# A change to a kernel

A Trainium2 kernel in raw Bass. Each change is traced through the code before it is run; then its result is given, and at the end why.

## The inputs

From the reference program:

~~~python
kernel_name = 'mk_prb_d2_jaxref_r8_1b3f9f'
~~~

The reference program's inputs, by name, type and shape:

~~~text
L0_attn_seq: float32 [4, 256, 256]
L0_attn_w_norm: float32 [256]
L0_attn_w_qkv: float32 [256, 6144]
L0_attn_w_out: float32 [2048, 256]
L0_attn_pm: float32 [2, 32, 16, 64]
L0_ffn_weight: float32 [256, 256]
L0_ffn_bias: float32 [256]
L0_ffn_ln_gamma: float32 [256]
L0_ffn_ln_beta: float32 [256]
L1_attn_w_qkv: float32 [2560, 256]
L1_attn_w_o: float32 [256, 2048]
L1_ffn_w_fc: float32 [1024, 256]
L1_ffn_w_proj: float32 [256, 1024]
~~~

## The kernel

This version passes the check below. Parts that the changes do not touch are left out, as marked.

~~~python
from contextlib import ExitStack
import numpy as np
import concourse.bass as bass
from concourse import mybir
F32 = mybir.dt.float32
F32R = mybir.dt.float32r
BF16 = mybir.dt.bfloat16
ALU = mybir.AluOpType
ACT = mybir.ActivationFunctionType
AX = mybir.AxisListType
P = 128
B, SEQ, DIM = 4, 256, 256
KC = DIM // P
H, DH = 32, 64
HKV = 4
HG = H // HKV
HC = H * DH // P
QKV1 = (H + 2 * HKV) * DH
FF = 4 * DIM
THETA = 10000.0
EPS_LN, EPS_BIT = 1e-5, 1e-6
EPS_RMS = float(np.finfo(np.float32).eps)
MAGIC = 1.5 * 2.0 ** 23
MASKED = -1e30
WQ0_PIECES = 4
RING = 6
ITS = B * HKV
UNITS = 6
C_ID, C_MASK, C_EVEN, C_ONE, C_QC, C_QS, C_KC, C_KS = (P * i for i in range(8))
C_ALL = 8 * P
# ... lines 31 to 40 left out
        cos = np.cos(ang).astype(np.float32)
        sin = np.sin(ang).astype(np.float32)
        cc, ss = np.concatenate([cos, cos], 1), np.concatenate([-sin, sin], 1)
        at = DH * t
# ... lines 45 to 49 left out
ORDER = ([("wq0T", j) for j in range(HC // 2)] + [("yT0", b) for b in range(B)]
# ... lines 51 to 53 left out
RING_QKV = 5
assert len(ORDER) % RING == 0
UNIT = {key: n for n, key in enumerate(ORDER)}
RELEASES = {"yT0": "act", "ffn0T": "act", "wq0T": "act", "score0": "dve", "qkvT": "dve", "probT0": "act",
            "out0": "dve", "fcT": "act", "projT": "act", "yT1": "dve"}
HI = {u: sum(w in ("qkvT", "yT1") for w, _ in ORDER[:n + 1]) for u, n in UNIT.items()}
def released(engine, n):
    return sum(RELEASES[what] == engine for what, _ in ORDER[:n + 1])
def build(nc, seq, w_qkv0, w_out0, pm, w_ffn0, bias0, w_qkv1, w_o1, w_fc, w_proj, vec, const, out):
    with ExitStack() as ctx:
        def sb(name, shape, dt=F32):
            return ctx.enter_context(nc.sbuf_tensor(name, shape, dt))
        def sem(name):
            return ctx.enter_context(nc.semaphore(name))
        bank = [ctx.enter_context(nc.psum_tensor(f"bank{i}", [P, 512], F32)) for i in range(8)]
        cst = sb("cst", [P, C_ALL])
# ... lines 70 to 78 left out
        ffac = sb("ffac", [P, 8, 8])
# ... lines 80 to 91 left out
        def at(name, offset, shape, dt=F32):
            ends[0] = max(ends[0], offset + 4 * int(np.prod(shape[1:])))
            return nc.alloc_sbuf_tensor_at(name, shape, dt, offset=base + offset)
        K = 1024
# ... lines 96 to 102 left out
        small = at("small", 77 * K, [P, 4, 2 * H * B])
        probT0 = at("probT0", 81 * K, [2 * H + 1, B * P])
        xrT = at("xrT", 83 * K, [P, KC, B * P])
        wout0 = at("wout0", 88 * K, [P, HC, DIM])
        wq0 = at("wq0", 104 * K, [P, KC, H * DH])
        y1 = at("y1", 104 * K, [P, B, 2, DIM])
        ffn_h = [at(f"ffn_h{t}", k * K, [P, FF]) for t, k in enumerate((104, 112, 108, 116, 120, 124, 128, 132))]
        kT = [at(f"kT{i}", 104 * K + 2 * K * i, [P, 2, SEQ], F32R) for i in range(2)]
        k_nat = at("k_nat", 108 * K, [P, 2, 2, 2, DH])
        rope_k = at("rope_k", 110 * K, [P, 2, 2, DH])
        oT = [[at(f"oT{i}_{w}", k * K + 4 * K * j, [P, 4, SEQ], F32R) for j, w in enumerate(("hi", "lo"))]
              for i, k in enumerate((112, 172))]
        nat_qkv = at("nat_qkv", 120 * K, [P, QKV1 // P, DIM])
        qT = [at(f"qT{i}", 120 * K + 8 * K * i, [P, HG, SEQ], F32R) for i in range(2)]
        q_raw = at("q_raw", 136 * K, [P, 2, 512])
# ... lines 118 to 123 left out
        q_nat = at("q_nat", 156 * K, [P, 2, HG, 2, DH])
        nat_proj = at("nat_proj", 164 * K, [P, 2, FF])
        rope_a = at("rope_a", 164 * K, [P, 2, 512])
        rope_b = at("rope_b", 168 * K, [P, 2, 512])
# ... lines 128 to 139 left out
        ld = {n: sem("ld_" + n) for n in ("x", "cst", "vec", "bias", "pm", "ffn0", "wout", "qkv", "o", "fc", "proj", "rope")}
# ... lines 141 to 158 left out
        sh_full, sh_hi, sh_done = sem("sh_full"), sem("sh_hi"), sem("sh_done")
        full = {6: sem("full6"), 7: sem("full7")}
        free = {6: sem("free6"), 7: sem("free7")}
        k_products = sem("k_products")
        qn_done, kn_done = sem("qn_done"), sem("kn_done")
# ... lines 164 to 168 left out
        FILLS = {7: ["q0", "kv", "qT0", "kT", "wo0", "qT2"], 6: ["q1", "qT1", "wo1", "qT3"]}
        PROJECT_UNITS = {0: "q0", 1: "kv", 2: "q1"}
        TURN_UNITS = {3: ("qT0", "qT1"), 4: ("kT",), 5: ("qT2", "qT3")}
        BEFORE, FIRST, INNER, LAST, AFTER = range(5)
        def present(b, kind):
            return [w for w in FILLS[b] if (w[0:2] == "wo" and kind in (INNER, LAST, AFTER))
                    or (w[0] in "qk" and kind in (BEFORE, FIRST, INNER))]
        def fills(b, it):
            return (it - 1) * len(FILLS[b]) + 2 * len(present(b, BEFORE))
        def place(what, it, kind):
            b = 7 if what in FILLS[7] else 6
            before = {BEFORE: 0, FIRST: len(present(b, BEFORE)), LAST: fills(b, ITS - 1), AFTER: fills(b, ITS - 1) + 1}
            return b, (before[kind] if kind in before else fills(b, it)) + present(b, kind).index(what)
        def iterations(engine, iteration):
            iteration(0, 0, FIRST)
            with engine.Fori(0, (ITS - B) // B) as i:
                for n in range(1, B + 1):
                    iteration(i * B + n, n % B, INNER)
            for n in (ITS - 3, ITS - 2, ITS - 1):
                iteration(n, n % B, LAST if n == ITS - 1 else INNER)
        def unit_heads(u):
            return (4, 4 * u, P) if u < 2 else (2, 2 * (u - 2), 2 * P)
        def head_places(u, par):
            heads, h, _ = unit_heads(u)
            c = 1 if u >= 2 else 0
            for odd in range(2):
                rows = slice(DH * odd, DH * odd + DH)
                yield (bank[4 + u % 2][rows, 0:P * heads].rearrange("p (j s q) -> p j s q", s=2, q=P)[:, :, odd, :],
                       *(oT[par][w][rows, h // 2:(h + heads) // 2, P * c:P * c + P] for w in range(2)))
        TILES = 8
        STEPS = TILES + 4
        SHADE = [("qkvT", j) for j in range(RING_QKV, QKV1 // 256)] + [("woT", j) for j in range(HC // 2)]
        SHADE_QKV = QKV1 // 256 - RING_QKV
        SHADE_STEPS = {0: (0, 1), 1: (2, 3), 2: (4, 5, 6), 3: (7, 8), 4: (9,), 5: (10,), 6: (11, 12)}
        PROJECT_STEPS = {7: ("q0", "q1"), 8: ("kv",)}
        TURN_STEPS = {9: ("qT0", "qT1"), 10: ("kT",), 11: ("qT2", "qT3")}
        def shade_places(n):
            what, j = SHADE[n]
            src = bank[6 + n % 2][:, :].rearrange("p (k n) -> p k n", k=2)
            if what == "qkvT":
                return [w[:, :, 256 * j:256 * j + 256] for w in qkvT], src
            return [w[:, 2 * j:2 * j + 2, :] for w in woT], src
        @block.sync
        def _(sp):
            sp.dma_start(cst[:, 0:C_QC], const[:, 0:C_QC]).then_inc(ld["cst"], 16)
            for w in range(2):
                for d in range(2):
                    sp.dma_start(pmn[:, w, :, d, :], pm[w, :, 0:2, :]).then_inc(ld["pm"], 16)
            wq0_cols = w_qkv0.rearrange("(c p) n -> p c n", p=P)
            piece = H * DH // WQ0_PIECES
            for i in range(WQ0_PIECES):
                sp.dma_start(wq0[:, :, piece * i:piece * i + piece],
                             wq0_cols[:, :, piece * i:piece * i + piece]).then_inc(ld_wq0[i], 16)
                if i == 0:
                    sp.dma_start(x[:, :, :, :], seq.rearrange("b (p e) d -> p b e d", e=2)).then_inc(ld["x"], 16)
            sp.dma_start(nat_ffn0[:, :, :], w_ffn0.rearrange("(c p) i -> p c i", p=P)).then_inc(ld["ffn0"], 16)
            sp.dma_start(nat_fc[:, :, :], w_fc.rearrange("(c p) n -> p c n", p=P)).then_inc(ld["fc"], 16)
            sp.dma_start(nat_proj[:, :, :], w_proj.rearrange("(c p) n -> p c n", p=P)).then_inc(ld["proj"], 16)
            sp.dma_start(wout0[:, :, :], w_out0.rearrange("(c p) n -> p c n", p=P)).then_inc(ld["wout"], 16)
            sp.dma_start(nat_qkv[:, :, :], w_qkv1.rearrange("(c p) n -> p c n", p=P)).then_inc(ld["qkv"], 16)
            sp.dma_start(cst[:, C_QC:C_ALL], const[:, C_QC:C_ALL]).then_inc(ld["rope"], 16)
            sp.wait_ge(filled, UNIT[("out0", B - 1)] + 1)
            sp.dma_start(nat_o[:, :, :], w_o1.rearrange("(c p) n -> p c n", p=P)).then_inc(ld["o"], 16)
            for b, w in ((7, "wo0"), (6, "wo1")):
                sp.wait_ge(free[b], place(w, ITS, AFTER)[1] + 1)
            sp.dma_start(out.rearrange("b (p e) d -> p b e d", e=2), x[:, :, :, :]).then_inc(stored, 16)
            sp.wait_ge(stored, 16)
        @block.scalar
        def _(act):
            act.dma_start(vecs[:, :, :], vec).then_inc(ld["vec"], 16)
            act.dma_start(m0[2 * H:2 * H + 1, :], bias0.rearrange("(a n) -> a n", a=1)).then_inc(ld["bias"], 16)
            def unit(what, j=0):
                n = UNIT[(what, j)]
                act.wait_ge(filled, n + 1)
                return bank[n % RING]
# ... lines 244 to 272 left out
            def fc_T(j):
                ps = unit("fcT", j)
                nc.scalar.activation(fcT[:, :, 256 * j:256 * j + 256], ps[:, :].rearrange("p (k n) -> p k n", k=KC),
                                     ACT.Identity, bias=neg_magic[:, 0:1]).then_inc(rel["act"], 1)
# ... lines 277 to 280 left out
            def qkv_hi(j):
                ps = unit("qkvT", j)
                nc.scalar.activation(qkvT[0][:, :, 256 * j:256 * j + 256], ps[:, :].rearrange("p (k n) -> p k n", k=KC),
                                     ACT.Copy).then_inc(hi_done, 1)
            def y1_hi(b):
                ps = unit("yT1", b)[:, :].rearrange("p (k e t) -> p k t e", k=KC, e=2)
                for k in range(KC):
                    ins = nc.scalar.activation(xT[0][:, k, SEQ * b:SEQ * b + SEQ].rearrange("p (t e) -> p t e", e=2),
                                               ps[:, k, :, :], ACT.Copy)
                ins.then_inc(hi_done, 1)
# ... lines 291 to 304 left out
            def copy_q(c, it, kind):
                b, n = place(f"q{c}", it, kind)
                act.wait_ge(full[b], n + 1)
                if kind != BEFORE:
                    act.wait_ge(qn_done, it * 2 + c + 1)
                nc.scalar.activation(q_raw[:, c, :], bank[b][:, :], ACT.Copy).then_inc(free[b], 1)
            def hi_lo_T(what, it, kind, par):
                b, n = place(what, it, kind)
                act.wait_ge(full[b], n + 1)
                if what == "kT":
                    dst = kT[par][:, :, :]
                    src = bank[b][:, :].rearrange("p (s t) -> p s t", s=2)
                else:
                    j = int(what[2])
                    c, h = j // 2, 4 * (j % 2)
                    dst = qT[par][:, h:h + 4, P * c:P * c + P]
                    src = bank[b][:, :].rearrange("p (h t) -> p h t", h=4)
                nc.scalar.activation(dst, src, ACT.Copy).then_inc(free[b], 1)
            def gelu(t):
                act.wait_ge(f_fc, t + 1)
                for half in range(2):
                    ins = nc.scalar.activation(ffn_h[t][:, 512 * half:512 * half + 512],
                                               bank[2 * (t % 2) + half][:, :], ACT.Gelu, scale=ffac[:, t, 0:1])
                ins.then_inc(f_gelu, 1)
            def hidden_hi(t, half):
                if 0 <= t < TILES:
                    act.wait_ge(f_T, 2 * t + half + 1)
                    nc.scalar.activation(hT[t % 2][0][:, 4 * half:4 * half + 4, :],
                                         bank[4][:, :].rearrange("p (k n) -> p k n", k=4),
                                         ACT.Copy).then_inc(f_hi, 1)
            def hidden_y(t):
                act.wait_ge(f_norm, t + 1)
                nc.scalar.activation(ffn_h[t][:, :], ffn_h[t][:, :], ACT.Identity, bias=ffac[:, t, 4:5],
                                     scale=ffac[:, t, 3:4]).then_inc(f_y, 1)
            nc.scalar.activation(table_use[:, 0:1], neg_magic[:, :], ACT.Gelu)
            act.wait_ge(f_fac, 1)
            for step in range(STEPS):
                hidden_hi(step - 3, 0)
                if 0 <= step - 2 < TILES:
                    hidden_y(step - 2)
                hidden_hi(step - 3, 1)
                if step < TILES:
                    gelu(step)
                if step == 1:
                    y1_hi(2)
                    y1_hi(3)
                for n in SHADE_STEPS.get(step, ()):
                    act.wait_ge(sh_full, n + 1)
                    (hi, _), src = shade_places(n)
                    nc.scalar.activation(hi, src, ACT.Copy).then_inc(sh_hi, 1)
                if step == min(PROJECT_STEPS):
                    copy_q(0, -1, BEFORE)
                    copy_q(1, -1, BEFORE)
                for what in TURN_STEPS.get(step, ()):
                    hi_lo_T(what, -1, BEFORE, 0)
            def probs(it, u, par, kind):
                n = it * UNITS + u
                if u >= 3 or kind != FIRST:
                    act.wait_ge(t_full, n - 2)
                act.wait_ge(s_max, n + 1)
                heads, h, wide = unit_heads(u)
                h += 8 * (u >= 2)
                for j in range(heads):
                    ins = nc.scalar.activation(prob[u % 3][:, wide * j:wide * j + wide], bank[u % 2][:, wide * j:wide * j + wide],
                                               ACT.Exp, bias=neg_max[par][:, h + j:h + j + 1],
                                               accum_out=sums[par][:, h + j:h + j + 1])
                ins.then_inc(s_exp, 1)
            def probs_T(it, u, early=False):
                n = it * UNITS + u
                act.wait_ge(t_full, n + 1)
                if not early:
                    act.wait_ge(pv_done, n - 1)
                nc.scalar.activation(probT[u % 2][0][:, :], bank[2 + u % 2][:, :], ACT.Copy).then_inc(t_hi, 1)
            def heads_hi(it, u, par, first=False):
                act.wait_ge(pv_done, it * UNITS + u + 1)
                if u == 0 and not first:
                    for b in (6, 7):
                        act.wait_ge(full[b], fills(b, it))
                for src, hi, _ in head_places(u, par):
                    ins = nc.scalar.activation(hi, src, ACT.Copy)
                ins.then_inc(o_hi, 1)
            def iteration(it, b_it, kind):
                par = b_it % 2
                for u in range(UNITS):
                    if u >= 2:
                        probs_T(it, u - 2, early=kind == FIRST and u < 4)
                    elif kind != FIRST:
                        probs_T(it - 1, u + 4)
                    if u in (0, 2) and kind != LAST:
                        copy_q(u // 2, it, kind)
                    if u >= 3:
                        heads_hi(it, u - 3, par, first=kind == FIRST)
                    elif kind != FIRST:
                        heads_hi(it - 1, u + 3, 1 - par)
                    probs(it, u, par, kind)
                    if kind != LAST:
                        for what in TURN_UNITS.get(u, ()):
                            hi_lo_T(what, it, kind, 1 - par)
            nc.scalar.activation(table_use[:, 1:2], neg_magic[:, :], ACT.Exp)
            iterations(act, iteration)
            for u in (4, 5):
                probs_T(ITS - 1, u)
                heads_hi(ITS - 1, u - 1, 1)
            heads_hi(ITS - 1, 5, 1)
        @block.gpsimd
        def _(pool):
            pool.memset(blk_k[:, :], 0.0).then_inc(zeroed, 1)
            pool.memset(blk_v[:, :], 0.0).then_inc(zeroed, 1)
            pool.wait_ge(zeroed, 2)
            pool.memset(probT0[2 * H:2 * H + 1, :], 1.0).then_inc(zeroed, 1)
            pool.wait_ge(zeroed, 3)
            pool.memset(neg_half[:, :, :], -0.5).then_inc(zeroed, 1)
            pool.wait_ge(zeroed, 4)
            def root(a, n):
                pool.wait_ge(root_in, n)
                pool.tensor_tensor(a, a, neg_half[:, 0:a.shape[1], 0:a.shape[2]], ALU.pow).then_inc(root_out, 1)
            def own(ins, n):
                ins.then_inc(s_pool, 1)
                pool.wait_ge(s_pool, n)
            root(tok[:, 0:1, :], 1)
            root(tok[:, 4:5, :], 2)
            for b in range(B):
                root(tok[:, 0:2, 2 * b:2 * b + 2], b + 3)
            OWN = 5
            def queries(c, it, kind, n):
                if True:
                    b, m = place(f"q{c}", it, kind)
                    pool.wait_ge(free[b], m + 1)
                    if kind != BEFORE:
                        if kind == FIRST:
                            for b in (6, 7):
                                pool.wait_ge(full[b], len(present(b, BEFORE)) - 1 + c)
                        else:
                            for b in (6, 7):
                                pool.wait_ge(full[b], fills(b, it) - 1 + c)
                    hi, lo = (q_nat[:, c, :, s, :] for s in range(2))
                    q, a, z = (t[:, c, :].rearrange("p (h d) -> p h d", h=HG) for t in (q_raw, rope_a, rope_b))
                    cos = cst[:, C_QC + DH * c:C_QC + DH * c + DH].rearrange("p (a n) -> p a n", a=1).to_broadcast([P, HG, DH])
                    sin = cst[:, C_QS + DH * c:C_QS + DH * c + DH].rearrange("p (a n) -> p a n", a=1)
                    half = DH // 2
                    pool.tensor_tensor(a, q, cos, ALU.mult)
                    for s in range(2):
                        dst, src = slice(half * s, half * s + half), slice(half * (1 - s), half * (1 - s) + half)
                        ins = pool.tensor_tensor(z[:, :, dst], q[:, :, src], sin[:, :, dst].to_broadcast([P, HG, half]), ALU.mult)
                    own(ins, n + 3 * c + 1)
                    pool.tensor_tensor(hi.bitcast(F32R), a, z, ALU.add)
                    own(pool.tensor_tensor(a, a, z, ALU.add), n + 3 * c + 2)
                    pool.tensor_tensor(lo, a, hi, ALU.subtract).then_inc(qn_done, 1)
            def keys(it, kind, n):
                pool.wait_ge(k_products, it + 2)
                k1, k2 = rope_k[:, 0, :, :], rope_k[:, 1, :, :]
                for w in range(2):
                    pool.tensor_tensor(k_nat[:, 0, :, w, :].bitcast(F32R), k1, k2, ALU.add)
                own(pool.tensor_tensor(k1, k1, k2, ALU.add), n + 3)
                for w in range(2):
                    ins = pool.tensor_tensor(k_nat[:, 1, :, w, :], k1, k_nat[:, 0, :, w, :], ALU.subtract)
                ins.then_inc(kn_done, 1)
            def prepare(it, kind, n):
                queries(0, it, kind, n)
                keys(it, kind, n)
                queries(1, it, kind, n)
            for step in range(TILES + 1):
                if step >= 1:
                    root(ffac[:, step - 1:step, 1:2], step + B + 2)
            pool.wait_ge(ld["rope"], 16)
            prepare(-1, BEFORE, 0)
            prepare(0, FIRST, OWN)
            with pool.Fori(1, ITS - 2) as it:
                prepare(it, INNER, OWN * (it + 1))
            prepare(ITS - 2, INNER, OWN * (ITS - 1))
        @block.vector
        def _(dve):
            count = [0]
            def link(ins):
                count[0] += 1
                ins.then_inc(s_dve, 1)
                dve.wait_ge(s_dve, count[0])
            def ask(dst, src, eps):
                dve.tensor_scalar(dst, src, eps, None, ALU.add).then_inc(root_in, 1)
            def unit(what, j=0):
                n = UNIT[(what, j)]
                dve.wait_ge(filled, n + 1)
                return bank[n % RING]
            def layer_stats(tiles):
                for t in tiles:
                    ins = dve.bn_stats(stats[:, t, :], x[:, t // 2, t % 2, :])
                link(ins)
                for t in tiles:
                    ins = dve.bn_aggr(mv[:, t, :], stats[:, t, :])
                link(ins)
            r, c, ms, rc, f1 = (tok[:, i, :] for i in (0, 1, 2, 0, 4))
            mean, var = mv[:, :, 0], mv[:, :, 1]
            dve.memset(neg_magic[:, :], -MAGIC)
            dve.wait_ge(ld["cst"], 16)
            dve.tensor_copy(ident_b[:, :], ident)
            for j in range(4):
                ins = dve.tensor_copy(mask_b[:, j, :], cst[:, C_MASK:C_MASK + P])
            ins.then_inc(const_done, 1)
            dve.wait_ge(ld["x"], 16)
            layer_stats(range(8))
            dve.tensor_scalar(rc, var, 1.0 + EPS_LN, EPS_LN * EPS_LN, ALU.mult, ALU.add).then_inc(root_in, 1)
# ... lines 506 to 521 left out
            def ternary(w, inverse):
                link(dve.tensor_scalar(w, w, inverse, 1.0, ALU.mult, ALU.min))
                return dve.tensor_scalar(w, w, -1.0, MAGIC, ALU.max, ALU.add)
# ... lines 525 to 566 left out
            def qkv_lo(j):
                ps = unit("qkvT", j)
                at = slice(256 * j, 256 * j + 256)
                dve.wait_ge(hi_done, HI[("qkvT", j)])
                dve.tensor_tensor(qkvT[1][:, :, at], ps[:, :].rearrange("p (k n) -> p k n", k=KC),
                                  qkvT[0][:, :, at].bitcast(F32), ALU.subtract).then_inc(rel["dve"], 1)
            def y1_lo(b):
                ps = unit("yT1", b)[:, :].rearrange("p (k e t) -> p k t e", k=KC, e=2)
                dve.wait_ge(hi_done, HI[("yT1", b)])
                for k in range(KC):
                    at = slice(SEQ * b, SEQ * b + SEQ)
                    ins = dve.tensor_tensor(xT[1][:, k, at].rearrange("p (t e) -> p t e", e=2), ps[:, k, :, :],
                                            xT[0][:, k, at].bitcast(F32).rearrange("p (t e) -> p t e", e=2), ALU.subtract)
                ins.then_inc(rel["dve"], 1)
            def norm1(b):
                dve.wait_ge(root_out, b + 3)
                for t in (2 * b, 2 * b + 1):
                    ins = dve.tensor_scalar(y1[:, b, t % 2, :], x[:, b, t % 2, :], mean[:, t:t + 1], r[:, t:t + 1],
                                            ALU.subtract, ALU.mult)
                ins.then_inc(y1_done, 1)
# ... lines 587 to 611 left out
            def hidden_stats(t):
                dve.wait_ge(f_gelu, t + 1)
                dve.bn_stats(fstat[:, t, 0:6], ffn_h[t][:, 0:512])
                link(dve.bn_stats(fstat[:, t, 6:12], ffn_h[t][:, 512:1024]))
                link(dve.bn_aggr(fmv[:, t, :], fstat[:, t, :]))
                fm, fv = fmv[:, t, 0:1], fmv[:, t, 1:2]
                ask(ffac[:, t, 1:2], fv, EPS_BIT)
                link(dve.reciprocal(ffac[:, t, 2:3], fv))
                link(dve.tensor_tensor(ffac[:, t, 2:3], ffac[:, t, 2:3], fv, ALU.mult))
            def hidden_factors(t):
                dve.wait_ge(root_out, t + B + 3)
                link(dve.tensor_scalar(ffac[:, t, 3:4], ffac[:, t, 1:2], ffac[:, t, 2:3], wscale[:, 2:3], ALU.mult, ALU.mult))
                dve.tensor_scalar(ffac[:, t, 4:5], ffac[:, t, 3:4], fmv[:, t, 0:1], -1.0, ALU.mult, ALU.mult).then_inc(f_norm, 1)
            def hidden_lo(t, half):
                dve.wait_ge(f_hi, 2 * t + half + 1)
                dve.tensor_tensor(hT[t % 2][1][:, 4 * half:4 * half + 4, :], bank[4][:, :].rearrange("p (k n) -> p k n", k=4),
                                  hT[t % 2][0][:, 4 * half:4 * half + 4, :].bitcast(F32), ALU.subtract).then_inc(f_lo, 1)
            def ffn_add(t):
                dve.wait_ge(f_out, t + 1)
                dve.tensor_tensor(x[:, t // 2, t % 2, :], x[:, t // 2, t % 2, :], bank[5][:, 0:DIM],
                                  ALU.add).then_inc(f_add, 1)
            def rope_k_products(it, kind):
                b, n = place("kv", it, kind)
                dve.wait_ge(full[b], n + 1)
                if kind != BEFORE:
                    dve.wait_ge(kn_done, it + 1)
                kv = bank[b][:, 0:2 * P].rearrange("p (c w d) -> p c w d", c=2, w=2)
                cos = cst[:, C_KC:C_KC + P].rearrange("p (c d) -> p c d", c=2)
                sin = cst[:, C_KS:C_KS + P].rearrange("p (c s d) -> p c s d", c=2, s=2)
                dve.tensor_tensor(rope_k[:, 0, :, :], kv[:, :, 0, :], cos, ALU.mult)
                for s in range(2):
                    d = DH // 2
                    ins = dve.tensor_tensor(rope_k[:, 1, :, d * s:d * s + d], kv[:, :, 0, d * (1 - s):d * (1 - s) + d],
                                            sin[:, :, s, :], ALU.mult)
                ins.then_inc(k_products, 1)
            def values(it, kind, par):
                b, n = place("kv", it, kind)
                if kind not in (BEFORE, FIRST):
                    dve.wait_ge(pv_done, it * UNITS)
                kv = bank[b][:, 0:2 * P].rearrange("p (c w d) -> p c w d", c=2, w=2)
                val = kv[:, :, 1, :].rearrange("p c (a d) -> p c a d", a=1).to_broadcast([P, 2, 2, DH])
                hi, lo = (v[par][:, :, s, :].rearrange("p c (t d) -> p c t d", t=2) for s in range(2))
                dve.tensor_copy(hi, val).then_inc(v_hi, 1)
                dve.wait_ge(v_hi, it + 2)
                dve.tensor_tensor(lo, val, hi.bitcast(F32), ALU.subtract).then_inc(free[b], 1)
            for step in range(STEPS):
                t = step - 3
                if 0 <= t < TILES:
                    hidden_lo(t, 0)
                if 1 <= step <= TILES:
                    hidden_stats(step - 1)
                if step == 1:
                    y1_lo(2)
                    y1_lo(3)
                if 0 <= t < TILES:
                    hidden_lo(t, 1)
                if 1 <= step <= TILES:
                    hidden_factors(step - 1)
                if t >= 1:
                    ffn_add(t - 1)
                for n in SHADE_STEPS.get(step, ()):
                    dve.wait_ge(sh_hi, n + 1)
                    (hi, lo), src = shade_places(n)
                    dve.tensor_tensor(lo, src, hi.bitcast(F32), ALU.subtract).then_inc(sh_done, 1)
                if "kv" in PROJECT_STEPS.get(step, ()):
                    dve.wait_ge(ld["rope"], 16)
                    rope_k_products(-1, BEFORE)
                    values(-1, BEFORE, 0)
            def maxima(it, u, par):
                dve.wait_ge(s_full, it * UNITS + u + 1)
                heads, h, _ = unit_heads(u)
                h += 8 * (u >= 2)
                dve.tensor_reduce(neg_max[par][:, h:h + heads], bank[u % 2][:, :].rearrange("p (h k) -> p h k", h=heads),
                                  AX.X, ALU.max, negate=True).then_inc(s_max, 1)
            def probs_lo(it, u):
                dve.wait_ge(t_hi, it * UNITS + u + 1)
                hi, lo = probT[u % 2]
                dve.tensor_tensor(lo[:, :], bank[2 + u % 2][:, :], hi[:, :].bitcast(F32), ALU.subtract).then_inc(t_lo, 1)
            def normalise(it, u, par):
                n = it * UNITS + u
                dve.wait_ge(s_exp, n + 1)
                heads, h, wide = unit_heads(u)
                h += 8 * (u >= 2)
                dve.reciprocal(rsum[par][:, h:h + heads], sums[par][:, h:h + heads]).then_inc(rs_done, 1)
                dve.wait_ge(rs_done, n + 1)
                for j in range(heads):
                    a = prob[u % 3][:, wide * j:wide * j + wide]
                    ins = dve.tensor_scalar(a, a, rsum[par][:, h + j:h + j + 1], None, ALU.mult)
                ins.then_inc(s_norm, 1)
            def heads_lo(it, u, par):
                dve.wait_ge(o_hi, it * UNITS + u + 1)
                for src, hi, lo in head_places(u, par):
                    ins = dve.tensor_tensor(lo, src, hi.bitcast(F32), ALU.subtract)
                ins.then_inc(o_done, 1)
            def add_out(e, it, kind, b_last):
                b, n = place(f"wo{e}", it, kind)
                dve.wait_ge(full[b], n + 1)
                dst = x[:, b_last, e, :]
                dve.tensor_tensor(dst, dst, bank[b][:, 0:DIM], ALU.add).then_inc(free[b], 1)
            def iteration(it, b_it, kind):
                par = b_it % 2
                for u in range(UNITS):
# ... lines 714 to 720 left out
                    elif kind != FIRST:
                        probs_lo(it - 1, u + 4)
                    if u >= 3:
                        heads_lo(it, u - 3, par)
                    elif kind != FIRST:
                        heads_lo(it - 1, u + 3, 1 - par)
                    if u == 1 and kind != LAST:
                        rope_k_products(it, kind)
                    if u == 2 and kind != LAST:
                        values(it, kind, 1 - par)
                if kind != FIRST:
                    add_out(0, it, kind, (b_it - 1) % B)
                    add_out(1, it, kind, (b_it - 1) % B)
            iterations(dve, iteration)
            normalise(ITS - 1, 5, 1)
# ... lines 736 to 742 left out
        def _(pe):
            def ring(what, j=0):
                n = UNIT[(what, j)]
                if n >= RING:
                    engine = RELEASES[ORDER[n - RING][0]]
                    pe.wait_ge(rel[engine], released(engine, n - RING))
                return bank[n % RING]
            def transposes(ps, blocks):
                for j, a in enumerate(blocks):
                    ins = pe.transpose(ps[:, P * j:P * j + P], a, ident)
                return ins
            pe.wait_ge(ld["cst"], 16)
            ones = cst[:, C_ONE:C_ONE + P]
            pe.wait_ge(ld["pm"], 64)
            for w in range(2):
                for j in range(2):
# ... lines 759 to 761 left out
            def g_products(j):
                pe.wait_ge(rel["act"], released("act", UNIT[("wq0T", j)]))
                for c in (2 * j, 2 * j + 1):
                    ins = pe.matmul(bank[6][0:2 * H, 0:DIM], blk_k[:, 64 * c:64 * c + 64], wq0T[:, j % 4, DIM * (c % 2):DIM * (c % 2) + DIM],
                                    start=c == 0, stop=c == HC - 1)
                ins.then_inc(g_mm, 1)
# ... lines 768 to 803 left out
            def qkv_T(j):
                ps = ring("qkvT", j)
                transposes(ps, [nat_qkv[:, c, P * k:P * k + P] for k in range(KC) for c in (2 * j, 2 * j + 1)]).then_inc(filled, 1)
# ... lines 807 to 841 left out
            def y1_T(b):
                ps = ring("yT1", b)
                pe.wait_ge(y1_done, b + 1)
                transposes(ps, [y1[:, b, e, P * k:P * k + P] for k in range(KC) for e in range(2)]).then_inc(filled, 1)
# ... lines 846 to 852 left out
            def fc(t):
                if t >= 2:
                    pe.wait_ge(f_gelu, t - 1)
                col = SEQ * (t // 2) + t % 2
                for half in range(2):
                    n = 0
                    for k in range(KC):
                        for s in range(2):
                            ins = pe.matmul(bank[2 * (t % 2) + half][:, :], xT[s][:, k, col:col + 2 * P - 1:2],
                                            fcT[:, k, 512 * half:512 * half + 512], start=n == 0, stop=n == 3)
                            n += 1
                ins.then_inc(f_fc, 1)
            def hidden_T(t, half):
                pe.wait_ge(f_y, t + 1)
                if t or half:
                    pe.wait_ge(f_lo, 2 * t + half)
                transposes(bank[4], [ffn_h[t][:, P * k:P * k + P] for k in range(4 * half, 4 * half + 4)]).then_inc(f_T, 1)
            def proj(t):
                pe.wait_ge(f_lo, 2 * t + 2)
                if t >= 1:
                    pe.wait_ge(f_add, t)
                n = 0
                for k in range(FF // P):
                    for s in range(2):
                        ins = pe.matmul(bank[5][:, 0:DIM], hT[t % 2][s][:, k, :], projT[:, k, :],
                                        start=n == 0, stop=n == 2 * FF // P - 1)
                        n += 1
                ins.then_inc(f_out, 1)
            def shade_T(n):
                if n >= 2:
                    pe.wait_ge(sh_done, n - 1)
                what, j = SHADE[n]
                if what == "qkvT":
                    blocks = [nat_qkv[:, c, P * k:P * k + P] for k in range(KC) for c in (2 * j, 2 * j + 1)]
                else:
                    pe.wait_ge(ld["o"], 16)
                    blocks = [nat_o[:, k, P * c:P * c + P] for c in (2 * j, 2 * j + 1) for k in range(2)]
                transposes(bank[6 + n % 2], blocks).then_inc(sh_full, 1)
            W = [(0, 0), (1, 0), (0, 1)]
            def group_cols(w, k, it, what):
                g = (it + 1) // B
                if what == "q":
                    return w[:, k, bass.ds(g * (HG * DH), HG * DH)]
                kv = w[:, k, H * DH:QKV1].rearrange("p (w n) -> p w n", w=2)
                return kv[:, :, bass.ds(g * DH, DH)]
            def tokens(c, s, k, b_next):
                return xT[s][:, k, SEQ * b_next + P * c:SEQ * b_next + P * c + P]
            def project_q(c, it, kind, b_next):
                b, n = place(f"q{c}", it, kind)
                if n > 0 or kind == INNER:
                    pe.wait_ge(free[b], n)
                i = 0
                for s, w in W:
                    for k in range(KC):
                        ins = pe.matmul(bank[b][:, :], tokens(c, s, k, b_next), group_cols(qkvT[w], k, it, "q"), start=i == 0, stop=i == 5)
                        i += 1
                ins.then_inc(full[b], 1)
            def project_kv(it, kind, b_next):
                b, n = place("kv", it, kind)
                pe.wait_ge(free[b], n)
                for c in range(2):
                    i = 0
                    for s, w in W:
                        for k in range(KC):
                            ins = pe.matmul(bank[b][:, P * c:P * c + P].rearrange("p (w d) -> p w d", w=2), tokens(c, s, k, b_next),
                                            group_cols(qkvT[w], k, it, "kv"), start=i == 0, stop=i == 5)
                            i += 1
                ins.then_inc(full[b], 1)
            def turn(what, it, kind):
                b, n = place(what, it, kind)
                pe.wait_ge(free[b], n)
                if what == "kT":
                    pe.wait_ge(kn_done, it + 2)
                    blocks = [k_nat[:, s, c, :, :].rearrange("p w d -> p (w d)") for s in range(2) for c in range(2)]
                else:
                    j = int(what[2])
                    c, h = j // 2, 4 * (j % 2)
                    pe.wait_ge(qn_done, it * 2 + 2 + c + 1)
                    blocks = [q_nat[:, c, h + i, :, :].rearrange("p s d -> p (s d)") for i in range(4)]
                transposes(bank[b], blocks).then_inc(full[b], 1)
            pe.wait_ge(rel["act"], released("act", len(ORDER) - 1))
            pe.wait_ge(rel["dve"], released("dve", UNIT[("yT1", 1)]))
            for step in range(STEPS):
                t = step - 3
                if t == 0:
                    pe.wait_ge(rel["dve"], released("dve", len(ORDER) - 1))
                if 0 <= t < TILES:
                    hidden_T(t, 0)
# ... lines 941 to 945 left out
                    proj(t - 1)
                if step == 1:
                    y1_T(2)
                    y1_T(3)
                for n in SHADE_STEPS.get(step, ()):
                    shade_T(n)
                for what in PROJECT_STEPS.get(step, ()):
                    if what == "kv":
                        project_kv(-1, BEFORE, 0)
                    else:
                        pe.wait_ge(sh_done, len(SHADE))
                        project_q(int(what[1]), -1, BEFORE, 0)
                for what in TURN_STEPS.get(step, ()):
                    turn(what, -1, BEFORE)
            def scores(it, u, par, kind):
                if u == 0 or u == 2:
                    for b in (6, 7):
                        pe.wait_ge(free[b], (len(present(b, BEFORE)) if kind == FIRST else fills(b, it)) - (u == 0))
                if u >= 2 or kind != FIRST:
                    pe.wait_ge(s_exp, it * UNITS + u - 1)
                elif u == 0:
                    pe.wait_ge(f_gelu, TILES)
                ps = bank[u % 2]
                heads, h, keys = unit_heads(u)
                c = 1 if u >= 2 else 0
                for j in range(heads):
                    for s in range(2):
                        pe.matmul(ps[:, keys * j:keys * j + keys], qT[par][:, h + j, P * c:P * c + P], kT[par][:, s, 0:keys],
                                  start=j == 0 and s == 0, stop=False, skip_group_check=True)
                diag = ps[:, :].rearrange("p (h k) -> p h k", h=heads)[:, :, P * c:P * c + P]
                pe.matmul(diag, ident_b[:, :], mask_b[:, 0:heads, :], start=False, stop=True,
                          skip_group_check=True).then_inc(s_full, 1)
            def prob_T(it, u, early=False):
                n = it * UNITS + u
                pe.wait_ge(s_norm, n + 1)
                if not early:
                    pe.wait_ge(t_lo, n - 1)
                transposes(bank[2 + u % 2], [prob[u % 3][:, P * j:P * j + P] for j in range(4)]).then_inc(t_full, 1)
            def heads_out(it, u, par, first=False):
# ... lines 985 to 988 left out
                elif u == 0:
                    pe.wait_ge(f_add, TILES)
                elif u == 2:
                    pe.wait_ge(o_done, 1)
# ... lines 993 to 1002 left out
            def project_out(e, it, kind, par):
                b, n = place(f"wo{e}", it, kind)
                pe.wait_ge(free[b], n)
                pe.wait_ge(o_done, it * UNITS)
                g = (it - 1) // B
                i = 0
                for s, w in W:
                    for j in range(4):
                        rhs = woT[w][:, bass.ds(g * 4 + j, 1), :].rearrange("p a n -> p (a n)")
                        ins = pe.matmul(bank[b][:, 0:DIM], oT[par][s][:, j, e:e + 2 * P - 1:2], rhs, start=i == 0, stop=i == 11)
                        i += 1
                ins.then_inc(full[b], 1)
            def iteration(it, b_it, kind):
                par = b_it % 2
                for u in range(UNITS):
                    scores(it, u, par, kind)
                    if kind != LAST:
                        what = PROJECT_UNITS.get(u, "")
                        if what == "kv":
                            project_kv(it, kind, (b_it + 1) % B)
                        elif what:
                            project_q(int(what[1]), it, kind, (b_it + 1) % B)
                    if u >= 2:
                        prob_T(it, u - 2, early=kind == FIRST and u < 4)
                    elif kind != FIRST:
                        prob_T(it - 1, u + 4)
                    if u >= 3:
# ... lines 1030 to 1047 left out
_INS = ["L0_attn_seq", "L0_attn_w_qkv", "L0_attn_w_out", "L0_attn_pm", "L0_ffn_weight", "L0_ffn_bias",
        "L1_attn_w_qkv", "L1_attn_w_o", "L1_ffn_w_fc", "L1_ffn_w_proj"]
_VECS = ["L0_ffn_ln_gamma", "L0_ffn_ln_beta", "L0_attn_w_norm"]
def kernel(**inputs):
# ... lines 1052 to 1055 left out
    for name in _INS:
        a = np.ascontiguousarray(inputs[name])
        arrays[f"in_{name}_dram"] = a
        args.append(nc.dram_tensor(f"in_{name}_dram", a.shape, mybir.dt.from_np(a.dtype), kind="ExternalInput").ap())
    arrays["vec_dram"] = np.ascontiguousarray(np.stack([np.asarray(inputs[n]).reshape(KC, P) for n in _VECS]).transpose(2, 0, 1))
    args.append(nc.dram_tensor("vec_dram", (P, len(_VECS), KC), F32, kind="ExternalInput").ap())
    arrays["const_dram"] = constants()
    args.append(nc.dram_tensor("const_dram", (P, C_ALL), F32, kind="ExternalInput").ap())
    args.append(nc.dram_tensor("out_0_dram", (B, SEQ, DIM), F32, kind="ExternalOutput").ap())
# ... lines 1065 to 1068 left out
~~~

## The check

Each version is built for the chip and then run in the instruction-level simulator with its race detector on. The run must end, and the outputs must be finite and agree with the reference within bounds. A version can fail by a data race, a semaphore race, a deadlock, NaN or inf, wrong values, a read of memory that it has not written, or a refusal by the build. The simulator fills memory that was never written with NaN and refuses most reads of bytes that still belong to an earlier tile.

## Change 1, to the kernel above

~~~diff
--- before.py
+++ after.py
@@ -106,7 +106,7 @@
         wout0 = at("wout0", 88 * K, [P, HC, DIM])
         wq0 = at("wq0", 104 * K, [P, KC, H * DH])
         y1 = at("y1", 104 * K, [P, B, 2, DIM])
-        ffn_h = [at(f"ffn_h{t}", k * K, [P, FF]) for t, k in enumerate((104, 112, 108, 116, 120, 124, 128, 132))]
+        ffn_h = [at(f"ffn_h{t}", k * K, [P, FF]) for t, k in enumerate((104, 112, 108, 116, 128, 132, 112, 116))]
         kT = [at(f"kT{i}", 104 * K + 2 * K * i, [P, 2, SEQ], F32R) for i in range(2)]
         k_nat = at("k_nat", 108 * K, [P, 2, 2, 2, DH])
         rope_k = at("rope_k", 110 * K, [P, 2, 2, DH])
@@ -199,9 +199,9 @@
         STEPS = TILES + 4
         SHADE = [("qkvT", j) for j in range(RING_QKV, QKV1 // 256)] + [("woT", j) for j in range(HC // 2)]
         SHADE_QKV = QKV1 // 256 - RING_QKV
-        SHADE_STEPS = {0: (0, 1), 1: (2, 3), 2: (4, 5, 6), 3: (7, 8), 4: (9,), 5: (10,), 6: (11, 12)}
-        PROJECT_STEPS = {7: ("q0", "q1"), 8: ("kv",)}
-        TURN_STEPS = {9: ("qT0", "qT1"), 10: ("kT",), 11: ("qT2", "qT3")}
+        SHADE_STEPS = {0: (0, 1), 1: (2, 3), 2: (4, 5, 6), 3: (7, 8), 4: (9, 10), 5: (11, 12)}
+        PREPARE_STEPS = {5: [("q0", -1), ("q1", -1)], 6: [("kv", -1)], 7: [("qT0", -1), ("qT1", -1)], 8: [("kT", -1)],
+                         9: [("qT2", -1), ("qT3", -1)], 10: [("q0", 0), ("q1", 0)], 11: [("kv", 0)]}
         def shade_places(n):
             what, j = SHADE[n]
             src = bank[6 + n % 2][:, :].rearrange("p (k n) -> p k n", k=2)
@@ -342,6 +342,11 @@
                 hidden_hi(step - 3, 0)
                 if 0 <= step - 2 < TILES:
                     hidden_y(step - 2)
+                for what, it in PREPARE_STEPS.get(step - 1, ()):
+                    if what in ("q0", "q1"):
+                        copy_q(int(what[1]), it, FIRST if it == 0 else BEFORE)
+                    elif what != "kv":
+                        hi_lo_T(what, it, BEFORE, 0)
                 hidden_hi(step - 3, 1)
                 if step < TILES:
                     gelu(step)
@@ -352,11 +357,6 @@
                     act.wait_ge(sh_full, n + 1)
                     (hi, _), src = shade_places(n)
                     nc.scalar.activation(hi, src, ACT.Copy).then_inc(sh_hi, 1)
-                if step == min(PROJECT_STEPS):
-                    copy_q(0, -1, BEFORE)
-                    copy_q(1, -1, BEFORE)
-                for what in TURN_STEPS.get(step, ()):
-                    hi_lo_T(what, -1, BEFORE, 0)
             def probs(it, u, par, kind):
                 n = it * UNITS + u
                 if u >= 3 or kind != FIRST:
@@ -390,7 +390,7 @@
                         probs_T(it, u - 2, early=kind == FIRST and u < 4)
                     elif kind != FIRST:
                         probs_T(it - 1, u + 4)
-                    if u in (0, 2) and kind != LAST:
+                    if u in (0, 2) and kind == INNER:
                         copy_q(u // 2, it, kind)
                     if u >= 3:
                         heads_hi(it, u - 3, par, first=kind == FIRST)
@@ -663,6 +663,10 @@
                 if step == 1:
                     y1_lo(2)
                     y1_lo(3)
+                if ("kv", -1) in PREPARE_STEPS.get(step - 1, ()):
+                    dve.wait_ge(ld["rope"], 16)
+                    rope_k_products(-1, BEFORE)
+                    values(-1, BEFORE, 0)
                 if 0 <= t < TILES:
                     hidden_lo(t, 1)
                 if 1 <= step <= TILES:
@@ -673,10 +677,8 @@
                     dve.wait_ge(sh_hi, n + 1)
                     (hi, lo), src = shade_places(n)
                     dve.tensor_tensor(lo, src, hi.bitcast(F32), ALU.subtract).then_inc(sh_done, 1)
-                if "kv" in PROJECT_STEPS.get(step, ()):
-                    dve.wait_ge(ld["rope"], 16)
-                    rope_k_products(-1, BEFORE)
-                    values(-1, BEFORE, 0)
+            rope_k_products(0, FIRST)
+            values(0, FIRST, 1)
             def maxima(it, u, par):
                 dve.wait_ge(s_full, it * UNITS + u + 1)
                 heads, h, _ = unit_heads(u)
@@ -724,9 +726,9 @@
                         heads_lo(it, u - 3, par)
                     elif kind != FIRST:
                         heads_lo(it - 1, u + 3, 1 - par)
-                    if u == 1 and kind != LAST:
+                    if u == 1 and kind == INNER:
                         rope_k_products(it, kind)
-                    if u == 2 and kind != LAST:
+                    if u == 2 and kind == INNER:
                         values(it, kind, 1 - par)
                 if kind != FIRST:
                     add_out(0, it, kind, (b_it - 1) % B)
@@ -949,14 +951,16 @@
                     y1_T(3)
                 for n in SHADE_STEPS.get(step, ()):
                     shade_T(n)
-                for what in PROJECT_STEPS.get(step, ()):
+                for what, it in PREPARE_STEPS.get(step, ()):
+                    kind = FIRST if it == 0 else BEFORE
                     if what == "kv":
-                        project_kv(-1, BEFORE, 0)
+                        project_kv(it, kind, it + 1)
+                    elif what in ("q0", "q1"):
+                        if it < 0:
+                            pe.wait_ge(sh_done, len(SHADE))
+                        project_q(int(what[1]), it, kind, it + 1)
                     else:
-                        pe.wait_ge(sh_done, len(SHADE))
-                        project_q(int(what[1]), -1, BEFORE, 0)
-                for what in TURN_STEPS.get(step, ()):
-                    turn(what, -1, BEFORE)
+                        turn(what, it, kind)
             def scores(it, u, par, kind):
                 if u == 0 or u == 2:
                     for b in (6, 7):
@@ -1016,7 +1020,7 @@
                 par = b_it % 2
                 for u in range(UNITS):
                     scores(it, u, par, kind)
-                    if kind != LAST:
+                    if kind == INNER:
                         what = PROJECT_UNITS.get(u, "")
                         if what == "kv":
                             project_kv(it, kind, (b_it + 1) % B)
~~~

### Trace

1. The hunks, in order.
 - `ffn_h`: tiles t4 to t7 move from 120, 124, 128, 132 K to 128, 132, 112, 116 K.
 - Tables: SHADE work now ends at step 5. `PREPARE_STEPS` replaces the project and turn tables, covers it = -1 in steps 5 to 9, and adds it = 0 in steps 10 and 11 (banks 6 and 7, `full`, `free`).
 - ACT: copies of q and turned tiles run one step after the PE step, between the two `hidden_hi` calls. The old block goes, and `iteration` copies q only for INNER.
 - DVE: k products and values for it = -1 run at step 7, and those for it = 0 after the loop. `iteration` does them only for INNER.
 - PE: one loop over `PREPARE_STEPS`, and `iteration` projects only for INNER.
 - The gpsimd block has no hunk.

2. Does t6 overwrite t1 too early? Each tile is 1024 x 4 = 4 KiB, so t1 and t6 both hold 112-116 K. `gelu(6)` is at ACT step 6. `hidden_hi(1, 1)` at ACT step 4 waits `f_T` >= 4, which follows the last transpose of t1. For t7 over t3 (116-120 K), `hidden_hi(3, 1)` at step 6 waits `f_T` >= 8 before `gelu(7)` at step 7. Both closed.

3. Do t4 and t5 at 128-136 K hit `nat_qkv` (120-140 K)? Its last reader is SHADE n = 4 at step 2. ACT waits `sh_full` >= 5 in step 2, and `gelu(4)` is issued at step 4. Closed by `act.wait_ge(sh_full, n + 1)`.

4. Early destinations of it = -1: `qT[0]` is at 120-128 K, which no ffn tile uses now. `kT[0]` at 104 K lies on t0, and its ACT copy comes at step 9, long after `f_T` >= 2. `rope_k` at 110 K lies on t2 (108-112 K). DVE writes it at step 7 after `hidden_lo(4, 0)`, whose `f_hi` >= 9 implies t2 was turned. The neighbours of `q_nat` at 156-164 K are partly in left-out lines and are not judged.

5. Fill numbers for it = 0. Bank 7 has five BEFORE fills (q0, kv, qT0, kT, qT2) and bank 6 has three. So q0 is fill 5, kv is fill 6 and q1 is fill 3. `project_q(0)` waits `free[7]` >= 5, whose fifth increment is the qT2 copy at ACT step 10. `project_kv` waits `free[7]` >= 6, from `copy_q(0, 0, FIRST)` at ACT step 11. These copies need PE transposes of step 9 and the q0 product of step 10, all issued earlier. The counts agree.

6. The it = -1 chain depends on gpsimd as well. PE step 7 now runs `turn("qT0", -1, BEFORE)`, which executes `pe.wait_ge(qn_done, it * 2 + 2 + c + 1)`, that is -2 + 2 + 0 + 1 = 1. Who raises `qn_done` first? Only the last line of `queries`: `pool.tensor_tensor(lo, a, hi, ALU.subtract).then_inc(qn_done, 1)`, called first from `prepare(-1, BEFORE, 0)`.

7. When can gpsimd reach it? Its program places the whole loop `for step in range(TILES + 1)` of roots before `prepare(-1, BEFORE, 0)`. The last trip, step = 8, is `root(ffac[:, 7:8, 1:2], 14)` and waits `root_in` >= 14. The earlier asks are 1 and 2 for the two norms' first factors and 3 to 6 for the batches. Then tile t's ask is number t + 7, so tile 7 is number 14. That ask sits in `hidden_stats(7)`.

8. When does DVE issue `hidden_stats(7)`? The condition `1 <= step <= TILES` with `step - 1` gives DVE step 8. In the same step, before it, stands `hidden_lo(t, 0)` with t = 5, which executes `dve.wait_ge(f_hi, 2 * t + half + 1)`, that is `f_hi` >= 11.

9. What gives `f_hi` = 11? `hidden_hi(5, 0)` at ACT step 8 waits `f_T` >= 11. The eleventh `f_T` is `hidden_T(5, 0)`. PE issues that at its step 8, from the printed `if 0 <= t < TILES: hidden_T(t, 0)` with t = step - 3 = 5. PE issues step 8 only after it passes the `qn_done` wait at the end of step 7.

10. The cycle is therefore:
 - PE step 7 waits for gpsimd's `qn_done` = 1.
 - gpsimd waits for `root_in` = 14 from DVE step 8.
 - DVE step 8 waits for `f_hi` = 11 from ACT step 8.
 - ACT step 8 waits for `f_T` = 11 from PE step 8.

 Can an alternative increment break it? The only asks after the batch roots, in the printed code, are the eight of `hidden_stats`. `root` number n matches them one for one, since the passing code satisfies 14 exactly at tile 7. PE waits block its own stream; the Trainium skill says TensorE only pulls weight loads ahead of matmuls, while matmuls keep program order. So `hidden_T(5, 0)` cannot pass the blocked wait.

11. Was the old order free of this? Old PE step 9 held the first `turn`. By then `hidden_T(5, 0)` and `hidden_T(6, 0)` were already issued, DVE could finish step 8, and gpsimd could leave the root loop. Moving the turns from step 9 to step 7 while leaving gpsimd's order alone closes the ring. PE lines 941 to 945 are left out, but they stand after `hidden_T(t, 0)` inside the step, so they cannot supply `hidden_T(5, 0)` at step 7 unless they repeat it, which the count of `f_T` would not allow.

12. Remaining places. gpsimd's `queries(0, 0, FIRST)` waits `full[7]` >= 4 and `full[6]` >= 2, which cover qT0 and qT1 as readers of `q_nat`; for c = 1 it waits 5 and 3, covering qT2 and qT3. `values(0, FIRST, 1)` comes after DVE's final `ffn_add(7)`, so after the last projection. `scores(0, ...)` counts on 5 and 3 frees, or one fewer at u = 0, and PE has already waited for `free[7]` >= 5 and `free[6]` >= 3 before the it = 0 projections. No earlier failure shows there.

13. Weighing. The memory moves and the fill counts close in the printed lines. The ring of PE step 7, gpsimd, DVE step 8, ACT step 8 and PE step 8 holds on every schedule, because each link is a plain wait in program order. It is met before any it = 0 work starts. The forecast is that the run stops with the engines waiting on one another.

Verdict before the run: it deadlocks (chance of passing: 3 in 100).

### Result

The version deadlocked.

~~~text
DeadlockException: Deadlock detected!
simulate(): machine quiescent with 33 timeline(s) still parked — deadlock:
  core 0 I-1221: parked on SemWait { wait: SyncWait { sync_type: semaphore, id: 124, ant_name: Some("root_in"), wait_mode: sem_ge_imm, wait_value: Some(14), wait_reg: None }, receive_overhead_ns: 35 }
  core 0 I-135: parked on SemWait { wait: SyncWait { sync_type: semaphore, id: 163, ant_name: Some("free7"), wait_mode: sem_ge_imm, wait_value: Some(96), wait_reg: None }, receive_overhead_ns: 0 }
  core 0 I-1772: parked on SemWait { wait: SyncWait { sync_type: semaphore, id: 153, ant_name: Some("f_hi"), wait_mode: sem_ge_imm, wait_value: Some(11), wait_reg: None }, receive_overhead_ns: 7 }
[cut]
~~~

## Trying a fix

Steps 6 to 10 found it: DVE's root for tile 7 is the `root_in` wait for 14, and the `f_hi` wait for 11 is `hidden_lo(5, 0)`. gpsimd must run `prepare(-1, BEFORE, 0)` before that last root; its order is the fault, so the tables stay.

~~~diff
--- before.py
+++ after.py
@@ -465,8 +465,9 @@
                 queries(1, it, kind, n)
             for step in range(TILES + 1):
+                if step == TILES:
+                    pool.wait_ge(ld["rope"], 16)
+                    prepare(-1, BEFORE, 0)
                 if step >= 1:
                     root(ffac[:, step - 1:step, 1:2], step + B + 2)
-            pool.wait_ge(ld["rope"], 16)
-            prepare(-1, BEFORE, 0)
             prepare(0, FIRST, OWN)
             with pool.Fori(1, ITS - 2) as it:
~~~

After root 13, `prepare(-1, BEFORE, 0)` needs only the q copies of ACT step 6 and `k_products` of DVE step 7, none of which waits for PE to pass step 7. Root 14 follows, and no `root` or `s_pool` number changes. The main risk is space: `q_nat`, `rope_a` and `rope_b` are now written before tile 7's ask, and a left-out neighbour could still be in use. That seems unlikely, so a pass is favoured. Chance of passing: 85 in 100.

The patched version passed the check.

The run confirms that the ring is open; the patched version was not run on a chip. It cures the fault with more order than needed. "must run `prepare(-1, BEFORE, 0)`" is too strong: `queries(0, -1, BEFORE, 0)` suffices, or later turns. It gives up running root 14 before the rest. "DVE's root" is gpsimd's. "needs only" omits `ld["rope"]`. "before tile 7's ask" holds for c = 0 alone. The space doubt guessed at left-out neighbours.

## Why change 1 failed

The deciding rule comes from the code: each engine's stream stays behind its unmet wait, and these waits form a ring. Before change 1 the same Pool order was harmless, because the first turn came at PE step 9, behind `hidden_T(5, 0)`. A chip would hang too, since the Trainium skill's page on debugging hangs names an unsatisfiable set of semaphore waits as a usual cause.

The trace in hindsight. The forecast was right, and steps 6 to 10 decided it. Step 7 numbers the six earlier asks partly from left-out lines, and step 10 leans on the passing code for the count; the parked value 14 bears the count out. Step 11 rested on left-out PE lines for the second half of a step. The trace named no second fault, and none showed when the patched version passed. The stopped run did not settle the closed doubts on the memory of the moved tiles; the patched version keeps those moves and passed the check.

To carry over. When a wait on one engine's stream is moved to an earlier step, follow the awaited increment back through everything its own engine must issue first, and check that no link needs work the waiting engine issues only after the moved wait.
